# A change to a kernel

A Trainium2 kernel in Tile. Each change is traced through the code before it is run; then its result is given, and at the end why.

## The inputs

From the reference program:

~~~python
kernel_name = 'mk_xattn_seq_d2_seqx_r4_93c8c7'
~~~

The reference program's inputs, by name, type and shape:

~~~text
x: float32 [4, 512, 320]
ctx_768: float32 [4, 1601, 192]
L0_xattn_n1_g: float32 [320]
L0_xattn_n1_b: float32 [320]
L0_xattn_q1: float32 [320, 320]
L0_xattn_k1: float32 [320, 320]
L0_xattn_v1: float32 [320, 320]
L0_xattn_o1_w: float32 [320, 320]
L0_xattn_o1_b: float32 [320]
L0_xattn_n2_g: float32 [320]
L0_xattn_n2_b: float32 [320]
L0_xattn_q2: float32 [320, 320]
L0_xattn_k2: float32 [192, 320]
L0_xattn_v2: float32 [192, 320]
L0_xattn_o2_w: float32 [320, 320]
L0_xattn_o2_b: float32 [320]
L0_xattn_n3_g: float32 [320]
L0_xattn_n3_b: float32 [320]
L0_xattn_ff_w1: float32 [320, 2560]
L0_xattn_ff_b1: float32 [2560]
L0_xattn_ff_w2: float32 [1280, 320]
L0_xattn_ff_b2: float32 [320]
L1_xattn_n1_g: float32 [320]
L1_xattn_n1_b: float32 [320]
L1_xattn_q1: float32 [320, 320]
L1_xattn_k1: float32 [320, 320]
L1_xattn_v1: float32 [320, 320]
L1_xattn_o1_w: float32 [320, 320]
L1_xattn_o1_b: float32 [320]
L1_xattn_n2_g: float32 [320]
L1_xattn_n2_b: float32 [320]
L1_xattn_q2: float32 [320, 320]
L1_xattn_k2: float32 [192, 320]
L1_xattn_v2: float32 [192, 320]
L1_xattn_o2_w: float32 [320, 320]
L1_xattn_o2_b: float32 [320]
L1_xattn_n3_g: float32 [320]
L1_xattn_n3_b: float32 [320]
L1_xattn_ff_w1: float32 [320, 2560]
L1_xattn_ff_b1: float32 [2560]
L1_xattn_ff_w2: float32 [1280, 320]
L1_xattn_ff_b2: float32 [320]
~~~

## The kernel

This version passes the check below. Parts that the changes do not touch are left out, as marked.

~~~python
from collections import deque
from contextlib import ExitStack
import concourse.bass as bass
import concourse.tile as tile
from concourse import mybir
from concourse.masks import make_identity
from concourse._compat import with_exitstack
F32 = mybir.dt.float32
F32R = mybir.dt.float32r
I32 = mybir.dt.int32
AF = mybir.ActivationFunctionType
ALU = mybir.AluOpType
AX = mybir.AxisListType
PSUM = bass.MemoryType.PSUM
B, N, D = 4, 512, 320
S2, CTX = 1601, 192
H, DH = 20, 16
FF = 4 * D
L = 2
EPS = 1e-5
P = 128
NQ = N // P
G, HG = 5, 4
GD = HG * DH
SLOT = 32
GT = GD // SLOT
VW = DH + 1
NC2 = (S2 + P - 1) // P
DK = [(0, 0, 112), (1, 112, 112), (2, 224, 96)]
HK = [(0, 0, P), (1, P, 96), (2, P + 96, 96)]
CK = [(0, 0, 96), (1, 96, 96)]
KB = CTX // 32
RUN = NC2 * 32
TOK = S2 + 1
HALF = TOK // 2
WIDTHS = [RUN - 32 + max(0, min(32, S2 - (NC2 - 1) * P - 32 * i)) for i in range(4)]
WIDTHS[3] += TOK - S2
# ... lines 38 to 44 stand in the diff
REST = D - 2 * P
DB = D // SLOT
NAMES = (
    "n1_g n1_b q1 k1 v1 o1_w o1_b n2_g n2_b q2 k2 v2 o2_w o2_b n3_g n3_b ff_w1 ff_b1 ff_w2 ff_b2"
).split()
def slices(n, k):
    out, at = [], 0
    for i in range(k):
        w = n // k + (i < n % k)
        out.append((at, w))
# ... lines 55 to 58 left out
def kernel_body(ctx: ExitStack, tc: tile.TileContext, x, context, ws, out):
    nc = tc.nc
    dma = nc.sync.dma_start
    const = ctx.enter_context(tc.tile_pool(name="const", bufs=1))
    wpool = ctx.enter_context(tc.tile_pool(name="weights", bufs=1))
    one = ctx.enter_context(tc.tile_pool(name="one", bufs=1))
    two = ctx.enter_context(tc.tile_pool(name="two", bufs=2))
    three = ctx.enter_context(tc.tile_pool(name="three", bufs=3))
    shared = ctx.enter_context(tc.tile_pool(name="shared", bufs=1))
# ... lines 68 to 78 left out
    columns_of = const.tile([P, NC2 * H * VW + SLOT - VW], F32, name="vals")
    nc.gpsimd.memset(columns_of, 1.0)
    vals = columns_of[:, : NC2 * H * VW].rearrange("p (c h w) -> p c h w", h=H, w=VW)
    nmax = [const.tile([P, HG * NQ], F32, name=f"nmax{i}") for i in range(2)]
# ... lines 83 to 89 left out
    room = {"turn": 0, "first": 0}
    def take_rooms(l):
        room["layer"] = l
        for i in range(1, 3):
            kbuf[i] = shared.tile([P, KW], F32R, tag=f"kT{i}", name=f"kT{i}")
        qbuf[3] = shared.tile([P, 2, N], F32R, tag="rests", name="q3")
        free = shared.tile([P, NHC * D], F32, tag="second", name="stages")
        at = 0
        def part(n):
            nonlocal at
            at += n
            return free[:, at - n : at]
        room["low"], room["high"] = part(HALF), part(HALF)
        room["in"] = [part(2 * CTX).rearrange("p (c d) -> p c d", d=CTX) for _ in range(2)]
        room["turned"] = [part(2 * CTX).rearrange("p (k w) -> p k w", k=KB) for _ in range(2)]
        room["context"] = [
# ... lines 106 to 113 stand in the diff
    xs = [const.tile([P, NQ, D], F32, name=f"x{b}") for b in range(B)]
    loaded = {}
    def load_x(b):
        src = x[b].rearrange("(c p) d -> p c d", p=P)
        def part(t):
            dma(out=xs[b][:, t], in_=src[:, t])
            loaded[b] = clock["round"] if t == NQ - 1 else 1 << 30
        return [lambda t=t: part(t) for t in range(NQ)]
# ... lines 122 to 126 left out
    w1 = wpool.tile([P, 2, 2 * FF], F32, name="w1")
    w1_flat = w1.rearrange("p k f -> p (k f)")
    wk2 = w1_flat[:96, : 2 * D].rearrange("p (k d) -> p k d", d=D)
    b1 = wpool.tile([P, 2 * NHC], F32, name="b1")
# ... lines 131 to 133 left out
    loads = deque()
# ... lines 135 to 137 left out
    def load_rows(t, w, chunks):
        return [
            lambda k=k, at=at, n=n: dma(out=t[:n, k], in_=w[at : at + n, :].rearrange("(k d) c -> d k c", d=SLOT))
            for k, at, n in chunks
        ]
    def load_columns(t, v, chunks):
        with nc.allow_non_contiguous_dma(reason="a vector's elements go to partitions"):
            for k, at, n in chunks:
                dma(out=t[:n, k : k + 1], in_=v[at : at + n].rearrange("(k d o) -> d k o", d=SLOT, o=1))
    def load_row(t, v):
        dma(out=t, in_=v.rearrange("(o d) -> o d", o=1).to_broadcast([P, D]))
# ... lines 149 to 153 left out
    def load_norm(l, i):
        for t, v in ((lng[i], ws[l][f"n{i + 1}_g"]), (lnb[i], ws[l][f"n{i + 1}_b"])):
            load_columns(t, v, FK if i == 2 else HK)
            if i == 2:
                for half in range(2):
                    load_columns(t[half * REST :], v, [(2, 2 * P, REST)])
# ... lines 160 to 163 left out
    def load_out(l, name):
        return [
            lambda k=k, at=at, n=n: dma(
# ... lines 167 to 170 left out
    def load_cross(l):
        def rows(t, w):
            return [
                lambda k=k: dma(out=t[:96, k], in_=w[k * 96 : (k + 1) * 96, :].rearrange("(k d) c -> d k c", d=32))
# ... lines 175 to 182 left out
    def load_ff(l):
        def small():
            load_norm(l, 2)
            with nc.allow_non_contiguous_dma(reason="a vector's elements go to partitions"):
                dma(out=b1, in_=ws[l]["ff_b1"].rearrange("(c p) -> p c", p=P))
        def last_rows(half):
            dma(
                out=room["w1r"][half * REST : (half + 1) * REST, :],
                in_=ws[l]["ff_w1"][2 * P :, half * FF : (half + 1) * FF].rearrange("(k d) f -> d k f", d=SLOT),
# ... lines 192 to 202 stand in the diff
                out=w1[:, k, c : c + n],
# ... lines 204 to 210 stand in the diff
            self.l, self.kind, self.b, self.g = l, kind, b, g
            self.cross = kind == "cross"
            self.nkeys = S2 if self.cross else N
            self.nch = (self.nkeys + P - 1) // P
            self.moves = {"k": deque(), "q": deque()}
            self.moving = {"k": 0, "q": 0}
            self.open = 6 if self.cross else 3
# ... lines 218 to 223 left out
            self.steps = 2 * self.nch if kind != "ff" else 2 * NHC + NQ
            self.before = None
            self.others = []
            self.early = False
            self.own = {}
            self.pairs = self.hT = self.kvT = None
        @property
        def kT(self):
            return kbuf[(1, 0, 2)[self.m % 3] if self.cross else 2 * (self.m % 4 == 3)]
        @property
        def q(self):
            if not self.cross and self.m % 4 == 3:
                return kbuf[2][:, N : 3 * N].rearrange("p (e n) -> p e n", e=2)
            return qbuf[3 if self.early else self.m % 3 if self.cross else self.m % 4]
        def places(self):
            if self.cross:
                k = (1, 0, 2)[self.m % 3]
                return {("k", 0, i) for i in range(3)} if k == 0 else {("k", k)}, {("q", 3 if self.early else self.m % 3)}
            i = self.m % 4
            return ({("k", 2)}, {("k", 2)}) if i == 3 else ({("k", 0, i)}, {("q", i)})
        def is_free(self, what):
            owned = self.cross or self.m % 4 == 3
            return (not owned or room.get("layer") == self.l) and all(v.scored == v.nch for v in self.others[what])
        def keys(self, rows, c):
            r = min(P, self.nkeys - c * P)
            at = self.k0 + c * P
            return self.kT[rows, at : at + r]
    units = []
    for l in range(L):
        for kind in ("self", "cross"):
            for b in range(B):
                for g in range(G):
                    units.append(Unit(l, kind, b, g))
        for b in range(B):
            units.append(Unit(l, "ff", b, 0))
    at = 0
    for i, u in enumerate(units):
# ... lines 261 to 263 left out
    attn = [u for u in units if u.kind != "ff"]
    for i, u in enumerate(attn):
        u.n = i
        u.before = attn[i - 1] if i else None
        u.m = (i % (2 * B * G)) % (B * G)
        u.early = u.cross and u.m == 0
        u.k0 = 0 if u.cross or u.m % 4 == 3 else u.m % 4 * N
        mine = [v for v in attn[:i] if v.l == u.l]
# ... lines 272 to 279 stand in the diff
    start = {"on": True}
    NB = 8
    HELD = float("inf")
    expect = {"pe": 0.0, "act": 0.0, "dve": 0.0}
    bank_free = [0.0] * NB
    bank_of = {}
    def bank(name):
        i = min(range(NB), key=lambda i: bank_free[i])
        assert bank_free[i] < HELD, name
        t = psum.tile([P, 512], F32, tag=f"bank{i}", name=name)
        bank_of[id(t)] = [i, t, bank_free[i], 0.0]
        bank_free[i] = HELD
        return t
    def written(us, *tiles):
        expect["pe"] = max([expect["pe"]] + [bank_of[id(t)][2] + 0.05 for t in tiles]) + us
        for t in tiles:
            bank_of[id(t)][3] = expect["pe"] + 0.17
    def busy(engine, us, *tiles):
        expect[engine] = max([expect[engine]] + [bank_of[id(t)][3] + 0.05 for t in tiles]) + us
        for t in tiles:
            bank_free[bank_of[id(t)][0]] = expect[engine] + 0.09
    def warm(n):
        ps = bank("wps")
        for _ in range(n):
            nc.tensor.matmul(ps[:, : 4 * P], lhsT=ident, rhs=fill, start=True, stop=True)
        written(0.86 * n, ps)
        busy("act", 0.0, ps)
    def yes():
        return True
    def add(chain, cost, f, due, ready=yes, soon=yes):
        chains[chain].append((cost if isinstance(cost, tuple) else (cost,), due, ready, soon, f))
    def late_by(n):
        if clock["tiles"] is None or sum(chains[n][0][0]) < 0.1:
            return 0
        return 0 if (n in ALIKE) == clock["tiles"] else 3
    def pick():
        heads = [
            (q[0][1] + late_by(n), n)
            for n, q in chains.items()
            if q and q[0][2]() and q[0][3]() and (q[0][0][0] != LIGHT or clock["lights"])
        ]
        return min(heads)[1] if heads else None
    def run(chain):
        costs, _, ready, _, f = chains[chain].popleft()
        assert ready(), chain
        f()
        clock["credit"] -= sum(costs)
    def pace():
        todo = []
        for q in chains.values():
            due = 1 << 30
            for costs, d, *_ in reversed(q):
                due = min(due, d)
                todo.append((due, sum(costs)))
        most = total = 0.0
        for due, cost in sorted(todo):
# ... lines 336 to 344 left out
    def steps(beside, lights=1):
        tick()
        clock["lights"] = lights
        clock["tiles"] = True if beside is None else None
        done = 0
        while True:
            name = pick()
            if name is None:
                break
            cost = sum(chains[name][0][0])
            if cost >= 0.1:
                share = (2.2, 1.1) if beside else (9.0, 9.0) if beside is False else (0.5, 0.75, 1.5)
                least = cost * share[done] if done < len(share) else 3.0
                if clock["credit"] < (3.0 if beside is False else least):
                    break
                done += 1
                if clock["tiles"] is not None:
                    clock["tiles"] = name in ALIKE
            run(name)
            if cost == LIGHT:
                clock["lights"] -= 1
        clock["tiles"] = None
        carry()
    def until(test, name):
        while not test():
            assert chains[name], name
            run(name)
    def guess_root(var):
        a, h, y, z = (two.tile([P, NQ], F32, tag=f"root{i}", name=f"root{i}") for i in range(4))
# ... lines 374 to 379 left out
        eng.tensor_scalar(h, a, -0.5, None, ALU.mult)
        return h, y, z
    def better_root(h, y, z):
        eng = nc.vector if start["on"] else nc.gpsimd
        eng.tensor_tensor(z, y, y, ALU.mult)
        eng.tensor_tensor(z, z, h, ALU.mult)
# ... lines 386 to 393 stand in the diff
    def add_norm(l, b, i, put, done, due):
        xb = xs[b]
        s = {}
        def stats(t):
            if t == 0:
                hn_used.append(b)
                s["mv"] = two.tile([P, NQ, 2], F32, tag="mv", name="mv")
            st = three.tile([P, 6], F32, tag="st6", name="st6")
            nc.vector.bn_stats(st, xb[:, t, :])
            nc.vector.bn_aggr(s["mv"][:, t, :], st)
            busy("dve", 0.65)
        def root(step):
# ... lines 406 to 408 left out
            for _ in range(step + 1):
                better_root(*s["root"])
            s["round"] = clock["round"]
        def normalise(t):
            if t == 0:
                s["turned"] = one.tile([P, DB, NQ, SLOT], F32, tag="hturned", name="hturned")
            s["hn"] = one.tile([P, D], F32, tag="hn", name="hn")
            nc.vector.tensor_scalar(
                s["hn"], xb[:, t, :], s["mv"][:, t, 0:1], s["rstd"][:, t : t + 1], ALU.subtract, ALU.mult,
            )
            busy("dve", 0.4)
        def blocks(t):
            nc.vector.transpose(s["turned"][:, :, t, :], s["hn"])
            busy("dve", 0.45)
            s["round"] = clock["round"]
# ... lines 424 to 446 stand in the diff
            if t == 0:
                s["hn"] = one.tile([P, DB, NQ, SLOT], F32, tag="hturned", name="hturned").rearrange("p k t w -> p (k t w)")
            for k, at, n in HK:
                w = n // SLOT
                nc.vector.tensor_scalar(
                    s["hn"][:, t * D + at : t * D + at + n].rearrange("p (d k) -> p k d", k=w),
                    xb[:, t, at : at + n].rearrange("p (k d) -> p k d", k=w),
                    s["mv"][:, t, 0:1], s["rstd"][:, t : t + 1], ALU.subtract, ALU.mult,
                )
            busy("dve", 0.45)
            s["round"] = clock["round"]
        def turn(k, at, n):
            if k == 0:
                place()
            ps = bank("hps")
            for t in range(NQ):
                nc.tensor.transpose(ps[:n, t * P : (t + 1) * P], s["hn"][:, t * D + at : t * D + at + n], ident)
            written(0.5, ps)
            busy("act", 0.7, ps)
            to = s["hT"][:n, k].rearrange("p (i t w) -> p t i w", t=NQ, w=SLOT)
            src = ps[:n].rearrange("p (t i w) -> p t i w", t=NQ, w=SLOT)
            if start["on"] and k == 1:
                nc.vector.tensor_scalar(to, src, lng[i][:n, k : k + 1], lnb[i][:n, k : k + 1], ALU.mult, ALU.add)
            else:
                nc.scalar.activation(to, src, AF.Identity, bias=lnb[i][:n, k : k + 1], scale=lng[i][:n, k : k + 1])
# ... lines 472 to 487 stand in the diff
        for step in range(2):
            add(
                "norm", 0.0 if step else LIGHT, lambda step=step: root(step), due - ahead - 18 + step, yes,
                (lambda: clock["round"] > s["round"]) if step else yes,
# ... lines 492 to 526 stand in the diff
        c0, n = CGRP[i]
        t = room["in"][room["turn"] % 2]
        room["turn"] += 1
        rows = min(S2, (c0 + n) * P) - c0 * P
        full = rows // P
        if full:
            dma(
                out=t[:, :full, :],
                in_=context[b, c0 * P : (c0 + full) * P, :].rearrange("(c p) d -> p c d", p=P),
            )
        if rows % P:
            nc.vector.memset(t[rows % P // SLOT * SLOT :, full, :], 0.0)
            dma(out=t[: rows % P, full, :], in_=context[b, (c0 + full) * P : S2, :])
        ctx_in[b, i] = t, clock["round"]
    saved = [dram.tile([P, KB, RUN], F32, name=f"ctxT{b}") for b in range(B)]
    users = []
    o_way = [dram.tile([SLOT, H, N], F32, name=f"oway{i}") for i in range(2)]
    r_way = [dram.tile([H, N], F32, name=f"rway{i}") for i in range(2)]
    def add_turned(b, due, gap):
        s = {}
        def turn(i):
            c0, n = CGRP[i]
            t, _ = ctx_in.pop((b, i))
            s[i] = room["turned"][i % 2]
            for c in range(n):
                nc.vector.transpose(s[i][:, :, c * 32 : (c + 1) * 32], t[:, c, :])
                busy("dve", 0.3)
            if i + 2 < len(CGRP):
                load_context(b, i + 2)
            s["round"] = clock["round"]
        def save(i):
            c0, n = CGRP[i]
            dma(out=saved[b][:, :, c0 * 32 : (c0 + n) * 32], in_=s[i][:, :, : n * 32])
        for i in range(len(CGRP)):
            at = due - gap * (len(CGRP) - i)
            add("context", LIGHT, lambda i=i: turn(i), at, yes, lambda i=i: clock["round"] >= ctx_in[b, i][1] + 4)
            add("context", 0.0, lambda i=i: save(i), at + 1, yes, lambda: clock["round"] >= s["round"] + 1)
    def add_context(b, put, due, free):
        s = {}
        def load(k):
            if k == 0:
                s["cT"] = room["context"][b % 2]
            for i, (at, w) in enumerate(BANDS):
                dma(
# ... lines 571 to 574 left out
        def later(n):
            return lambda: clock["round"] >= s["round"] + n
        for k in range(2):
            add("context", 0.0, lambda k=k: load(k), due - 14 + 2 * k, free if k == 0 else yes, later(2) if k else yes)
        add("context", 0.0, lambda: put(s), due - 2, yes, later(5))
    def lead(u):
        if u.i == 0:
            return 0
        return units[u.i - (AHEAD - 1 if u.early else 2 if u.m == 0 else 1)].start
    def tiles_of(n):
        return [(f, min(SLOT, n - f)) for f in range(0, n, SLOT)]
    held = {"open": 0, "written": 0, "read": 0}
    errands = deque()
    pending = {"q": 0, "k": 0}
    movers = []
    def carry():
        room = 4
        for _, what, u in sorted(movers):
            todo = u.moves[what]
            while todo and todo[0][1]() and clock["round"] >= u.moving[what] + todo[0][2] and room > 0:
                room -= 2
                todo.popleft()[0]()
            if not todo:
# ... lines 598 to 603 stand in the diff
    def add_proj(u):
        chain = "early" if u.early else "proj"
        due = lead(u) - (9 if u.cross else 24)
        keys_due = due - 10 if u.cross else due
        first = units[u.i - u.g]
        if u.g == 0:
            def done_with(v):
                return v.made["kv"] == G and v.vmade[1] == v.nch
            if u.cross and not u.early:
                def free():
                    return u.b < 2 or done_with(units[u.i - 2 * G])
                add_context(u.b, lambda s: u.own.update(kv=s["cT"]), keys_due - 2, free)
            def hold_context():
# ... lines 617 to 623 stand in the diff
            if u.cross:
                add(chain, 0.0, hold_context, keys_due - 2, yes, lambda: "kv" in u.own)
            else:
                add(chain, 0.0, hold, due - 4, yes, lambda: "h" in u.own)
        def staged():
            users.append(u)
            return (two.tile([P, N], F32, tag=n, name=n) for n in ("low", "high"))
        def move(of, pairs, may, gap=0):
            def f():
                pending[of] -= 1
                u.moving[of] = clock["round"]
                for to, src in pairs():
                    queue = nc.sync
                    if start["on"]:
                        queue = (nc.sync, nc.scalar)[room["first"] % 2]
                        room["first"] += 1
                    queue.dma_start(out=to.bitcast(F32), in_=src)
                u.open -= 1
                if not u.open:
                    u.when = -9 if start["on"] else clock["round"]
            pending[of] += 1
            u.moves[of].append((f, may, gap))
            u.moving[of] = clock["round"]
            if (u.i, of, u) not in movers:
                movers.append((u.i, of, u))
# ... lines 649 to 652 left out
        def move_queries(high, low, cols, may, gap):
            for e in range(2):
                move(
                    "q", lambda e=e: [(u.q[(e + h) % 2 :: 2, e, cols], t) for h, t in enumerate((high, low))],
                    may, 0 if e else gap,
                )
        def both(part):
            w = N // 2
            at = part * w
            ps = bank("qkps")
            written(1.4, ps)
# ... lines 664 to 720 left out
        def keys_of_context(part):
# ... lines 722 to 739 left out
            def half(i):
                to = u.kT[:, i * HALF : (i + 1) * HALF]
# ... lines 742 to 768 left out
    def add_values(u):
        parts_k = CK if u.cross else HK
        wv = wv2 if u.cross else wv1
        def values(i, c):
# ... lines 773 to 799 left out
    def max_pairs(u):
        full = u.nkeys // 512
# ... lines 802 to 806 left out
        def full_two(heads, t, s):
            pss = []
# ... lines 809 to 817 left out
            if ns == 1:
                to = u.nm.rearrange("p (j t) -> p j t", t=NQ)[:, :, t]
            else:
                to = u.pm[:, t, :, s]
# ... lines 822 to 826 left out
        def rest_two(heads):
            pss = []
# ... lines 829 to 860 left out
    def max_end(u):
        parts = two.tile([P, SLOT], F32, tag="parts", name="parts")
# ... lines 863 to 866 left out
        turned = two.tile([P, SLOT], F32, tag="turned", name="turned")
# ... lines 868 to 870 left out
        def rows():
            for i in range(P // SLOT):
                part = slice(i * SLOT, (i + 1) * SLOT)
# ... lines 874 to 879 left out
    def add_finish(u):
# ... lines 881 to 883 left out
        def turn():
            way = o_way[u.b % 2]
            dma(out=way[:, u.g * HG : (u.g + 1) * HG].rearrange("s j n -> j s n"), in_=u.o)
            if u.g == G - 1:
                held["written"] += 1
                errands.append((clock["round"] + 3, yes, sums))
# ... lines 890 to 902 left out
        def read():
# ... lines 904 to 906 left out
            way, part = o_way[u.b % 2], {}
            def load(k, at, n):
                heads = slice(at // DH, (at + n) // DH)
                part[k] = two.tile([P, N], F32, tag="rT", name="rT")
# ... lines 911 to 916 left out
            def divide(k, n):
# ... lines 918 to 920 left out
            first, second, third = DK
# ... lines 922 to 926 left out
        def project(aT, t, part):
            cols = slice(part * D // 2, (part + 1) * D // 2)
# ... lines 929 to 960 left out
    def round_of(products):
        free = [0] * HG
        slots = {}
        for rows, passes, then, tiles, take in [f() for f in products]:
            at = max(free[j] for j in rows)
            for i, p in enumerate(passes):
                slots.setdefault(at + i, []).append((p, None if i else take, then if i == len(passes) - 1 else None, tiles))
            for j in rows:
                free[j] = at + len(passes)
        expect["pe"] += 0.11
        for at in sorted(slots):
            for _, take, _, tiles in slots[at]:
                if take:
                    take()
                    expect["pe"] = max([expect["pe"]] + [bank_of[id(t)][2] + 0.05 for t in tiles])
            expect["pe"] += 0.228
            for p, _, then, tiles in slots[at]:
                p()
                if then:
                    for t in tiles:
                        bank_of[id(t)][3] = expect["pe"] + 0.17
            for _, _, then, _ in slots[at]:
                if then:
                    then()
        expect["pe"] += 0.1
    def main(u, give, nxt):
        pr, raised = {}, {}
        def score(c, j):
            r = min(P, u.nkeys - c * P)
            rows = slice(j * SLOT, (j + 1) * SLOT)
            own = []
# ... lines 992 to 1006 left out
        last = nxt is None or nxt.kind == "ff"
        def values(c):
            r = min(P, u.nkeys - c * P)
            if u.g in (0, 2):
                until(lambda: units[u.i - u.g].vmade[u.g // 2] > c, "values")
            ps = bank("av")
            for j in range(HG):
                head = (c * H + u.g * HG + j) * VW
                nc.tensor.matmul(
                    ps[j * SLOT : (j + 1) * SLOT, :],
                    lhsT=columns_of[:r, head : head + SLOT],
                    rhs=pr.pop((c, j))[:r, :],
# ... lines 1019 to 1023 left out
            written(1.0, ps)
            busy("dve" if last else "act", 0.52, ps)
            if c == 0:
                u.o = two.tile([P, N], F32, tag="o", name="o")
                (nc.vector.tensor_copy if last else nc.scalar.copy)(u.o, ps)
            elif last:
# ... lines 1030 to 1034 left out
            if c == u.nch - 1:
                add_finish(u)
        for c in range(u.nch):
            extra = []
            if last:
                round_of([lambda j=j: score(c, j) for j in range(HG)])
                tick()
            else:
                products = []
                for odd in range(2):
                    if odd:
                        tick()
                    pair, rounds = give(2 * c + odd)
                    extra += rounds
# ... lines 1049 to 1058 stand in the diff
                    run(pick())
                round_of(e)
            if not last and c == u.nch - 3:
                max_reduce(nxt)
                max_end(nxt)
            if loads:
                loads.popleft()()
# ... lines 1066 to 1072 stand in the diff
            else:
                def done(u=u):
# ... lines 1075 to 1080 stand in the diff
            nonlocal done
            if room:
                for extra in give(done, True)[1]:
                    round_of(extra)
            done += n
            if done == u.steps - 1 and nxt is not None and nxt.kind != "ff":
                max_reduce(nxt)
                max_end(nxt)
            steps(True)
            for _ in range(n - 1):
                steps(False)
        if u.b == 0:
            take_hidden()
        hid = [t[:, i, :] for t in room["hid"] for i in range(3)]
# ... lines 1095 to 1112 stand in the diff
                for i, ps in enumerate(pss[e]):
                    rows = slice(i * REST, (i + 1) * REST)
                    nc.tensor.matmul(
                        ps,
                        lhsT=w1r[rows, (c + e) * P : (c + e + 1) * P],
                        rhs=natural(u.hT[rows, 2]),
                        start=ahead,
                        stop=not ahead,
                    )
                written(0.86, *pss[e])
        def gate(c, pss):
            gl = prs.tile([P, N], F32, tag="pr", name="gl")
            nc.scalar.activation(gl, pss[1], AF.Gelu, bias=b1[:, NHC + c : NHC + c + 1])
            nc.vector.scalar_tensor_tensor(hid[c], pss[0], b1[:, c : c + 1], gl, ALU.add, ALU.mult)
            busy("act", 0.6, pss[1])
            busy("dve", 0.66, pss[0])
# ... lines 1129 to 1149 stand in the diff
        for t in range(NQ):
            ps = bank("yps")
            for c in range(NHC):
                nc.tensor.matmul(
                    ps[:, :D],
                    lhsT=hid[c][:, t * P : (t + 1) * P],
                    rhs=w2[:, c, :],
                    start=(c == 0),
                    stop=(c == NHC - 1),
                )
            nc.vector.tensor_tensor(xs[u.b][:, t, :], ps[:, :D], xs[u.b][:, t, :], ALU.add)
            written(5.4, ps)
            busy("dve", 0.45, ps)
            if u.l == L - 1:
# ... lines 1164 to 1170 stand in the diff
            b = u.b + 1 if u.cross else 0
            if u.l == 0:
                load_context(b, 0)
                load_context(b, 1)
                if u.cross:
                    add_turned(b, u.start + 46, 6)
        if u.kind == "self" and u.m == 0 and u.l:
# ... lines 1178 to 1185 stand in the diff
            add_context(0, lambda s: units[u.i - u.m + B * G].own.update(kv=s["cT"]), u.start + 36, yes)
    def after(u):
        stage[u.b] += 1
        if u.b == B - 1:
            load_bias(u.l, ("self", "cross", "ff").index(u.kind) + 2)
            if u.kind == "self":
                loads.extend(load_out(u.l, "o2_w"))
            if u.kind == "cross" and u.l + 1 < L:
                loads.extend(load_out(u.l + 1, "o1_w"))
            if u.l + 1 < L:
                if u.kind == "ff":
                    loads.extend(load_cross(u.l + 1))
                elif u.kind == "self":
                    loads.extend(load_self(u.l + 1))
    def left(v):
        return sum(map(len, v.pairs))
    def at_hand(v):
        return v.when is not None and clock["round"] >= v.when + 4
    def at_once(v):
        chain = "early" if v.early else "proj"
        while not v.keyed:
            if not chains[chain][0][2]():
                for w in attn:
                    for todo in w.moves.values():
                        while todo and todo[0][1]():
                            todo.popleft()[0]()
            run(chain)
        for todo in v.moves.values():
            while todo:
                assert todo[0][1]()
                todo.popleft()[0]()
    def giver(u):
        ahead, coming = [], []
        for v in units[u.i + 1 : u.i + AHEAD + 1]:
            if v.kind == "ff":
                break
            coming.append(v)
            if v.i <= u.i + 2 and (v.i == u.i + 1 or u.kind != "ff") or v.early:
                ahead.append(v)
# ... lines 1225 to 1227 left out
        last = clock["round"]
        def give(h, alone=False):
# ... lines 1230 to 1232 left out
            last = clock["round"]
# ... lines 1234 to 1274 left out
    add_proj(units[0])
    warm(5)
    until(lambda: not chains["proj"], "proj")
    at_once(units[0])
    add_proj(units[1])
    add_values(units[0])
    run("proj")
    run("proj")
    for _ in range(2 * NQ + 2):
        run("norm")
    at_once(units[1])
    add_proj(units[2])
    first = units[0]
    first.pairs = max_pairs(first)
    for chain in ("proj", "proj", "values", None):
        round_of(first.pairs[0].popleft() + first.pairs[1].popleft())
        if chain:
            run(chain)
    at_once(units[2])
    run("values")
    max_reduce(first)
    max_end(first)
    loads.extend(load_x(2))
    for fs in (load_out(0, "o1_w"), load_x(3), load_cross(0)):
        loads.extend(fs)
    second = units[1]
    second.pairs = max_pairs(second)
    for _ in range(2):
        round_of(second.pairs[0].popleft() + second.pairs[1].popleft())
        run("values")
        run("values")
    start["on"] = False
    clock["credit"] = 0.0
    for u in units[3:SOON]:
        add_proj(u)
    for i, u in enumerate(units):
        nxt = units[i + 1] if i + 1 < len(units) else None
        before(u)
        if u.kind == "ff":
# ... lines 1314 to 1320 stand in the diff
            if v is not None and v.kind != "ff" and k == (SOON if not v.cross else AHEAD if v.early else 3):
                add_proj(v)
                if v.g == 0:
                    add_values(v)
        (ff_main if u.kind == "ff" else main)(u, giver(u), nxt)
_INS = ["x", "ctx_768"] + [f"L{l}_xattn_{n}" for l in range(L) for n in NAMES]
def kernel(**inputs):
# ... lines 1328 to 1334 left out
    for name in _INS:
        a = _np.ascontiguousarray(inputs[name])
        arrays[f"in_{name}_dram"] = a
        args[name] = nc.dram_tensor(
            f"in_{name}_dram", a.shape, _mybir.dt.from_np(a.dtype), kind="ExternalInput"
        ).ap()
    y = nc.dram_tensor("out_0_dram", (B, N, D), F32, kind="ExternalOutput").ap()
# ... lines 1342 to 1346 left out
~~~

## The check

Each version is built for the chip and then run in the instruction-level simulator with its race detector on. The run must end, and the outputs must be finite and agree with the reference within bounds. A version can fail by a data race, a semaphore race, a deadlock, NaN or inf, wrong values, a read of memory that it has not written, or a refusal by the build. The simulator fills memory that was never written with NaN and refuses most reads of bytes that still belong to an earlier tile. Tile gives a tile its slot at its first write; tiles of one tag take their slots in the order in which the code first writes them, while other ready work may be reordered; a deadlock over slots is found when the kernel is built.

## Change 1, to the kernel above

~~~diff
--- before.py
+++ after.py
@@ -38,7 +38,7 @@
 BANDS = [(sum(WIDTHS[:i]), w) for i, w in enumerate(WIDTHS)]
 KW = NC2 * P
 NHC = FF // P
-AHEAD = 8
+AHEAD = 10
 GAP = 3
 PARTS = [(0, 2 * HG), (2 * HG, H)]
 FK = [(0, 0, P), (1, P, P)]
@@ -106,8 +106,9 @@
             w1_flat[:96, 2 * D : 2 * D + 2 * TOK].rearrange("p (k w) -> p k w", k=2),
             one.tile([96, 2, TOK], F32, tag="ctxT", name="ctxT"),
         ]
+    def take_rests():
+        room["w1r"] = shared.tile([P, FF], F32, tag="rests", name="w1r")
     def take_weights():
-        room["w1r"] = shared.tile([P, FF], F32, tag="rests", name="w1r")
         room["w2"] = shared.tile([P, NHC, D], F32, tag="second", name="w2")
     def take_hidden():
         room["hid"] = [shared.tile([P, 3, N], F32, tag=f"kT{i}", name=f"hid{i}") for i in range(1, 3)]
@@ -192,11 +193,11 @@
             )
         second = ws[l]["ff_w2"].rearrange("(c p) f -> p c f", p=P)
         return (
-            [small]
-            + [lambda half=half: last_rows(half) for half in range(2)]
-            + [lambda c=c: dma(out=room["w2"][:, c], in_=second[:, c]) for c in range(NHC)]
+            [small],
+            [lambda half=half: last_rows(half) for half in range(2)],
+            [lambda c=c: dma(out=room["w2"][:, c], in_=second[:, c]) for c in range(NHC)],
         )
-    def load_first(l):
+    def load_first(l, cols):
         n = 2 * FF // 5
         return [
             lambda k=k, at=at, c=c: dma(
@@ -204,7 +205,7 @@
                 in_=ws[l]["ff_w1"][at : at + P, c : c + n].rearrange("(k d) f -> d k f", d=SLOT),
             )
             for k, at, _ in FK
-            for c in range(0, 2 * FF, n)
+            for c in (i * n for i in cols)
         ]
     class Unit:
         def __init__(self, l, kind, b, g):
@@ -272,8 +273,8 @@
         u.others = [
             {w for p in u.places()[k] for w in [v for v in mine if p in v.places()[0] | v.places()[1]][-1:]} for k in range(2)
         ]
-    chains = {n: deque() for n in ("divide", "project", "norm", "context", "early", "proj", "values")}
-    clock = {"round": 0, "credit": 0.0, "lights": 0, "tiles": None}
+    chains = {n: deque() for n in ("divide", "project", "norm", "scale", "context", "early", "proj", "values")}
+    clock = {"round": 0, "credit": 0.0, "lights": 0, "tiles": None, "ff": False}
     ALIKE = ("project", "early", "proj", "values")
     LIGHT = 0.01
     stage = [0] * B
@@ -386,8 +387,9 @@
         eng.tensor_scalar(z, z, 1.5, None, ALU.add)
         eng.tensor_tensor(y, y, z, ALU.mult)
     hn_used = []
-    EARLIER = 10
-    FIRST = 2
+    EARLIER = 14
+    LANDS = (4, 2)
+    bands = deque()
     readers = []
     def may_overwrite():
         return len(readers) < 2 or readers[-2]()
@@ -424,23 +426,26 @@
         def place():
             s["hT"] = two.tile([P, 3, N], F32, tag="hT", name="hT")
             readers.append(done)
-        def move(part):
-            if part == 0:
-                place()
-            k, k0, n, to = parts[part]
-            for band in range(P // SLOT):
-                dma(
-                    out=s["hT"][to : to + n, k, band * P : (band + 1) * P],
-                    in_=s["turned"][band * SLOT : (band + 1) * SLOT, k0 : k0 + n // SLOT].rearrange("p k t w -> p k (t w)"),
-                )
-            s["round"] = clock["round"]
-            if part == len(parts) - 1:
-                hn_used.pop()
+        def move(part, band):
+            k, k0, n, to = part
+            dma(
+                out=s["hT"][to : to + n, k, band * P : (band + 1) * P],
+                in_=s["turned"][band * SLOT : (band + 1) * SLOT, k0 : k0 + n // SLOT].rearrange("p k t w -> p k (t w)"),
+            )
+            moved[k] = clock["round"]
+            left[0] -= 1
+            if not left[0]:
+                hn_used.remove(b)
+        def spread():
+            place()
+            for part in parts:
+                for band in range(P // SLOT):
+                    bands.append((clock["round"] + 1, lambda part=part, band=band: move(part, band)))
         def affine(k, n):
             nc.gpsimd.tensor_scalar(
                 s["hT"][:n, k], s["hT"][:n, k], lng[i][:n, k : k + 1], lnb[i][:n, k : k + 1], ALU.mult, ALU.add,
             )
-            s["round"] = clock["round"]
+            s["scaled"] = clock["round"]
         def biased(t):
             nc.gpsimd.tensor_tensor(xb[:, t, :], xb[:, t, :], brow[(3 * l + i) % 2], ALU.add)
         def plain(t):
@@ -472,16 +477,21 @@
             if k == 2:
                 for t in range(NQ):
                     biased(t)
-                hn_used.pop()
+                hn_used.remove(b)
                 put(s["hT"])
-        first = i == 0 and b < FIRST
-        ahead = 0 if first else EARLIER
+        first = i == 0 and b < 2 and l == 0 or i == 1 and b == 0
+        ahead = 0 if first or i == 2 else EARLIER
         parts = [(0, 0, P, 0), (1, 4, 96, 0), (2, 7, 96, 0)]
         if i == 2:
             parts = [(0, 0, P, 0), (1, 4, P, 0), (2, 8, REST, 0), (2, 8, REST, REST)]
-        for t in range(NQ):
+        left, moved = [len(parts) * P // SLOT], {}
+        def later(n, key="round"):
+            return lambda: clock["round"] >= s[key] + n
+        def together(f):
+            return [lambda ts=ts: [f(t) for t in ts] for ts in (((0, 1), (2, 3)) if i == 2 else ((0,), (1,), (2,), (3,)))]
+        for t, f in enumerate(together(stats)):
             add(
-                "norm", LIGHT, lambda t=t: stats(t), due - ahead - 22 + t,
+                "norm", LIGHT, f, due - ahead - 22 + t,
                 (lambda: stage[b] == 3 * l + i and not hn_used and b in loaded) if t == 0 else yes,
                 (lambda: b == 0 or clock["round"] >= loaded[b] + 5) if t == 0 else yes,
             )
@@ -492,35 +502,36 @@
             )
         if first:
             for t in range(NQ):
-                add(
-                    "norm", LIGHT, lambda t=t: plain(t), due - 13 + t, yes,
-                    yes if t else lambda: clock["round"] >= s["round"] + 1,
-                )
+                add("norm", LIGHT, lambda t=t: plain(t), due - 13 + t, yes, yes if t else later(1))
             for k, at, n in HK:
                 add(
-                    "norm", 0.58, lambda k=k, at=at, n=n: turn(k, at, n), due - 6 + 2 * k, yes,
-                    lambda: clock["round"] >= s["round"] + 1,
+                    "norm", 0.58, lambda k=k, at=at, n=n: turn(k, at, n), due - 6 + 2 * k,
+                    may_overwrite if k == 0 else yes, later(1),
                 )
             return
+        for t, f in enumerate(together(lambda t: (normalise(t), blocks(t)))):
+            add("norm", LIGHT, f, due - ahead - 13 + t, yes, yes if t else later(1))
+        add("norm", 0.0, spread, due - ahead - 6, may_overwrite, later(1))
+        def there(k):
+            return lambda: k in moved and (k < 2 or not left[0])
+        def landed(k):
+            return lambda: clock["round"] >= moved[k] + LANDS[i == 2] and clock["round"] > s.get("scaled", 0)
+        for k, n in enumerate((P, P, P) if i == 2 else (P, 96, 96)):
+            add("scale", 0.0, lambda k=k, n=n: affine(k, n), due - 6 + k, there(k), landed(k))
+        add("scale", 0.0, lambda: put(s["hT"]), due - 2, yes, later(1, "scaled"))
         for t in range(NQ):
-            both = (lambda t: (normalise(t), blocks(t)),) if i == 2 else (normalise, blocks)
-            for j, f in enumerate(both):
-                add(
-                    "norm", LIGHT, lambda t=t, f=f: f(t), due - ahead - 15 + 2 * t + j, yes,
-                    yes if t or j else lambda: clock["round"] >= s["round"] + 1,
-                )
-        for part in range(len(parts)):
             add(
-                "norm", 0.0, lambda part=part: move(part), due - ahead - 6,
-                yes if part else may_overwrite, yes if part else lambda: clock["round"] >= s["round"] + 1,
+                "scale", 0.0, lambda t=t: (biased(t), s.update(scaled=clock["round"])), due - 2 + t, yes,
+                later(1, "scaled"),
             )
-        def apart(n):
-            return lambda: clock["round"] >= s["round"] + n
-        for k, n in enumerate((P, P, P) if i == 2 else (P, 96, 96)):
-            add("norm", 0.0, lambda k=k, n=n: affine(k, n), due - ahead + k, yes, apart(1 if k else 3))
-        add("norm", 0.0, lambda: put(s["hT"]), due - 4, yes, apart(1))
-        for t in range(NQ):
-            add("norm", 0.0, lambda t=t: (biased(t), s.update(round=clock["round"])), due - 4 + t, yes, apart(1))
+    def until_normed(test):
+        while not test():
+            if chains["scale"] and chains["scale"][0][2]():
+                run("scale")
+            elif bands:
+                bands.popleft()[1]()
+            else:
+                run("norm")
     CGRP = [(c0, min(2, NC2 - c0)) for c0 in range(0, NC2, 2)]
     ctx_in = {}
     def load_context(b, i):
@@ -598,6 +609,10 @@
                 movers.remove((u.i, what, u))
         while errands and room > 0 and clock["round"] >= errands[0][0] and errands[0][1]():
             errands.popleft()[2]()
+        few = 6 if clock["ff"] else min(room + 1, 3)
+        while bands and few > 0 and clock["round"] >= bands[0][0]:
+            bands.popleft()[1]()
+            few -= 1
     def split(low, high):
         nc.gpsimd.tensor_copy(high.bitcast(F32R), low)
         nc.gpsimd.tensor_tensor(low, low, high, ALU.subtract)
@@ -617,7 +632,7 @@
                 until(lambda: "kv" in u.own, "context")
                 u.kvT = u.own["kv"]
             def hold():
-                until(lambda: "h" in u.own, "norm")
+                until_normed(lambda: "h" in u.own)
                 u.hT = u.own["h"]
                 if not u.cross:
                     u.kvT = u.own["h"]
@@ -1049,10 +1064,15 @@
                     products += [lambda j=j: score(c, j) for j in ((2, 3) if odd else (0, 1))] + pair
                 round_of(products)
             u.scored = c + 1
-            if extra:
+            if extra and u.cross:
                 round_of(extra[0])
             flush()
             late.append(lambda c=c: values(c))
+            if extra and not u.cross:
+                round_of(extra[0])
+            if last and c == u.nch - 1:
+                for _ in range(4):
+                    begin(units[u.i + 1])
             steps(None, 1 if extra or c == u.nch - 1 else 2)
             for i, e in enumerate(extra[1:]):
                 if i and next_cost() is not None:
@@ -1066,7 +1086,7 @@
     ff_read = []
     norms = deque(u for u in units if u.g == 0)
     def add_norms(i):
-        while norms and norms[0].i <= i + (1 if norms[0].kind == "ff" else AHEAD + 1 if norms[0].early else 8):
+        while norms and norms[0].i <= i + ((1 if norms[0].b else 3) if norms[0].kind == "ff" else AHEAD + 1 if norms[0].early else 8):
             u = norms.popleft()
             if u.kind == "ff":
                 add_norm(u.l, u.b, 2, lambda t, u=u: setattr(u, "hT", t), lambda u=u: u in ff_read, u.start - 4)
@@ -1075,6 +1095,29 @@
                     return u.made["q"] == G and (u.cross or u.made["k"] == G and u.vmade[1] == u.nch)
                 due = lead(u) - (10 if u.cross else 28)
                 add_norm(u.l, u.b, int(u.cross), lambda t, u=u: u.own.update(h=t), done, due)
+    def natural(tokens):
+        return tokens.rearrange("p (i t w) -> p t i w", t=NQ, w=SLOT)
+    def first_layer(u, c, i, k, ps, start, stop):
+        nc.tensor.matmul(
+            ps,
+            lhsT=w1[:, k, i * FF + c * P : i * FF + (c + 1) * P],
+            rhs=natural(u.hT[:, k]),
+            start=start,
+            stop=stop,
+        )
+    ORDER = (NHC - 2,) + tuple(range(0, NHC - 2, 2))
+    begun = []
+    def begin(u):
+        if len(begun) == 2 * len(FK):
+            return
+        i, k = divmod(len(begun), len(FK))
+        if k == 0:
+            until_normed(lambda: u.hT is not None)
+            begun.append(bank("fps"))
+        else:
+            begun.append(begun[-1])
+        first_layer(u, ORDER[0], i, k, begun[-1], k == 0, False)
+        written(0.86, begun[-1])
     def ff_main(u, give, nxt):
         done = 0
         def beside(room, n):
@@ -1095,18 +1138,10 @@
         hc = one.tile([P, NHC - 6, N], F32, tag="ctxT", name="hid")
         hid += [hc[:, i, :] for i in range(NHC - 6)]
         w1r, w2 = room["w1r"], room["w2"]
-        def natural(tokens):
-            return tokens.rearrange("p (i t w) -> p t i w", t=NQ, w=SLOT)
         def full(c, pss, ahead):
             for i, ps in enumerate(pss):
                 for k, at, n in FK:
-                    nc.tensor.matmul(
-                        ps,
-                        lhsT=w1[:, k, i * FF + c * P : i * FF + (c + 1) * P],
-                        rhs=natural(u.hT[:, k]),
-                        start=ahead and k == 0,
-                        stop=not ahead and k == 1,
-                    )
+                    first_layer(u, c, i, k, ps, ahead and k == 0, not ahead and k == 1)
             written(1.71 * len(pss), *pss)
         def rests(c, pss, ahead):
             for e in range(2):
@@ -1129,21 +1164,25 @@
         def banks():
             return [[bank("fps") for _ in range(2)] for _ in range(2)]
         pss = None
-        for c in range(0, NHC, 2):
+        for j, c in enumerate(ORDER):
             ahead = pss is not None
+            some = []
             if not ahead:
                 beside(True, 2)
-                pss = banks()
+                some = begun[:: len(FK)]
+                begun.clear()
+                pss = [some, [bank("fps") for _ in range(2)]] if some else banks()
             for e in range(2):
                 if e or ahead:
                     beside(ahead and not e, 2)
-                full(c + e, pss[e], not ahead)
+                if e or not some:
+                    full(c + e, pss[e], not ahead)
             these, pss = pss, None
             if not ahead:
                 rests(c, these, False)
-                if c + 2 < NHC:
+                if j + 1 < len(ORDER):
                     pss = banks()
-                    rests(c + 2, pss, True)
+                    rests(ORDER[j + 1], pss, True)
             for e in range(2):
                 gate(c + e, these[e])
         ff_read.append(u)
@@ -1164,7 +1203,7 @@
                 dma(out=out[u.b, t * P : (t + 1) * P, :], in_=xs[u.b][:, t, :])
             beside(True, 1)
         after(u)
-    EARLY = 7
+    EARLY = 6
     SOON = 5
     def before(u):
         if u.kind == "cross" and u.g == 1 and u.b + 1 < B or u.kind == "self" and u.m == EARLY - 2:
@@ -1178,8 +1217,13 @@
             take_rooms(u.l)
         if u.kind == "cross" and u.m == B * G - 1:
             take_weights()
-            second = load_ff(u.l)
-            loads.extend(second[:1] + load_first(u.l) + second[1:])
+            loads.extend(load_first(u.l, (0, 1, 3)) + load_ff(u.l)[2])
+        if u.kind == "cross" and u.m == B * G - 3:
+            take_rests()
+            small, rests, _ = load_ff(u.l)
+            loads.extend(small + rests)
+        if u.kind == "cross" and u.m == B * G - 2:
+            loads.extend(load_first(u.l, (4, 2)))
         if u.kind == "self" and u.m == EARLY:
             if u.l == 0:
                 add_turned(0, u.start + 22, 2)
@@ -1314,7 +1358,8 @@
             flush()
             now(loads)
             loads.clear()
-            until(lambda: u.hT is not None, "norm")
+            until_normed(lambda: u.hT is not None)
+        clock["ff"] = u.kind == "ff"
         add_norms(i)
         for k in (3, SOON, AHEAD):
             v = units[i + k] if i + k < len(units) else None
~~~

### Trace

1. Hunks in order.
- `AHEAD` 8 to 10: `lead`, `add_norms`, `giver`, early `add_proj`.
- `take_rests` split from `take_weights`: `w1r`, tag "rests" (shared with `q3`).
- `load_ff` returns three lists; `load_first(l, cols)` loads chosen 512-column pieces of `w1`.
- New chain "scale", `clock["ff"]`.
- `EARLIER` 14, `LANDS`, `bands`; `FIRST` removed.
- `move` is now one DMA per band; `spread` queues them; `hn_used.remove(b)`; `s["scaled"]`.
- `first` redefined; `together`; `affine`, `put`, `biased` move to "scale"; `until_normed`.
- `carry` drains `bands`; `hold` uses `until_normed`.
- `main`: `extra[0]` reordered; `begin` called four times on the last chunk.
- `add_norms`: ff of batch 0 is added three units ahead.
- `natural`, `first_layer`, `ORDER`, `begun`, `begin`: PSUM tags `bank{i}`.
- `ff_main` follows `ORDER`.
- `EARLY` 6; weight loads spread over m = 17, 18, 19.
- The main loop sets `clock["ff"]`.

2. Constants. FF = 1280, NHC = 10, `ORDER` = (8, 0, 2, 4, 6). TOK = 1602, NC2 = 13, B*G = 20. `w1_flat` has 5120 columns: k = 0 is [0, 2560), k = 1 is [2560, 5120). `wk2` is [0, 640) and `room["context"][0]` is [640, 3844).

3. `load_first` coverage. n = 512, and pieces (4, 2) at m = 18 plus (0, 1, 3) at m = 19 make all five, for both k. The ten `w2` loads, `small` and both `last_rows` halves are each queued once. Nothing is dropped.

4. Do the earlier `w1` writes overwrite live context or `wk2`?
- At m = 18 the flat ranges are [2048, 2560), [1024, 1536), [4608, 5120) and [3584, 4096). None touches `wk2`; three touch `context[0]`.
- `s["cT"] = room["context"][b % 2]` puts batches 0 and 2 there, so the last users are m = 10..14. m = 15..19 use the `ctxT` tile.
- Batch 2's readers were traced long before: their mains ended by m = 14.
- Piece 0, which covers `wk2`, waits for `before` of m = 19. The keys of m = 19 were added at m = 16 (k = 3). The line forcing them before its scores is left out, as before the change.
- The split spares `wk2` exactly.

5. Has `begin` its weights in trace order? It runs in main of m = 19 (`last` is true, since `nxt.kind == "ff"`) at c = 12.
- With `ORDER[0]` = 8, i = 0 reads columns [1024, 1152), in piece 2. i = 1 reads 1280 + 1024 = [2304, 2432), in piece 4.
- These four DMAs were queued at m = 18. `loads.popleft()()` runs once per chunk, 13 per cross unit. m = 17 adds 3 loads and m = 18 adds 4, so all are traced during m = 18 at the latest.
- m = 19 adds 6 + 10 = 16 loads; the remainder go through `now(loads)` before `ff_main`.
- Chunk 9 reads [1152, 1280) and [2432, 2560), the same pieces.

6. `small` moves to m = 17. It writes `lng[2]`, `lnb[2]` and `b1`. Their readers are `affine` with i = 2 and `gate` of the previous layer, all traced long before. The first new reader is `affine` of ff batch 0. `add_norms` adds that norm at i = ff − 3, which is m = 17, but `stats` needs `stage[b] == 3*l + 2` and the scale steps follow `spread`. `small` is popped on the first chunks of m = 17 if the queue is otherwise empty, well before the band moves. The old order popped it at m = 19, so the write precedes the read by the round gaps alone, with a wide margin.

7. Tag "rests". `q3` serves only `u.early` (cross m = 0) through `qbuf[3]`; self units with m % 4 == 3 use `kbuf[2]`. Its reads end at cross m = 0, and `w1r` is first written at m = 17. The slot is free. In the next layer `q3` is written after the ff units, because `is_free` demands `room.get("layer") == self.l`. With AHEAD 10, early `add_proj` comes at self m = 10, after `take_rooms` at m = 0.

8. PSUM flags in `begin`.
- Call 1: i = 0, k = 0, new bank A, start True.
- Call 2: k = 1, `begun[-1]` = A, start False.
- Call 3: new bank B, start True. Call 4: B again.
- `begun` = [A, A, B, B] and `begun[::2]` = [A, B].
- In `ff_main` j = 0, `ahead` is False, `full(8)` is skipped and `full(9, pss[1], True)` starts fresh banks. `rests(8, these, False)` has `start=False, stop=True` and closes all four.
- `rests(ORDER[1]=0, pss, True)` starts the next four; j = 1 completes them through `full(..., False)`. j = 2 and 3 repeat this for c = 2 and 4, and j = 4 (c = 6) has no look-ahead.
- The Trainium skill, "PSUM — Partial Sum Buffer", says a first matmul clears the written bits only of its own bank. A and B stay `HELD` until `gate`, so no other start lands in them.
- At peak, `these` and `pss` hold 8 banks, equal to NB. The pending `values(12)` bank is released by `flush()` before `ff_main`.
- For ff batches 1..3, `begun` is empty and `banks()` is used.

9. Band moves against `hturned` (one slot). `stats(0)` of the next norm needs `not hn_used`, and `hn_used.remove(b)` happens only after the last band. Every reader of the old tile is therefore traced before the new tile's first write. `left` = 3·128//32 = 12, or 16 for i = 2, matching the queued moves.

10. Is `affine` traced before its bands? `there(k)` is true after the first band of part k for k < 2.
- In paced running `landed(k)` adds `moved[k] + 4` rounds (2 for ff). `moved[k]` is refreshed by each band. A gap long enough needs `carry` to move no band for that many rounds. `few` is `min(room + 1, 3)`; the loop stops reducing `room` at 0, giving `few` ≥ 1, and ff rounds allow 6. The lines of `tick` are left out.
- In `until_normed`, `run("scale")` checks only `ready`, ignoring `landed`. After `spread`, one band is popped, `0 in moved` holds, and `affine(0)` runs over all 512 columns with three bands untraced. It would read unwritten `hT`, and the later bands would land unscaled.
- This arises only if a forced call meets partly moved bands.

11. Which forced calls can meet that state?
- Startup: `first` covers l = 0, b = 0 and 1, which use no bands. The six `stats`/`root` steps plus four `plain` match the ten `run("norm")` calls.
- `hold` is gated by `"h" in u.own`; the forcing paths `until` and `at_once` come from lines partly left out.
- `begin`: ff batch 0's norm has two to three cross units of about 26 rounds each, so it is probably finished.
- ff batches 1..3: the norm is added in the iteration of the previous ff, of 24 steps, with due `u.start - 4`. It needs 2 stats, 2 roots, 2 normalise steps and `spread` (about 8 rounds), 16 bands at 6 per round (3 rounds), then landings. `together`, `LANDS[1] = 2` and `few = 6` shorten this path. It fits in 24 rounds provided `hn_used` is empty early. After all bands are moved forcing is harmless.

12. `may_overwrite` on `turn(0)` guards the `hT` slot for the new `first` cases. In the norms moved by bands, `brow` reads in `biased` follow `put` in one chain; the earlier reading of `xb` by `normalise` precedes them in trace order.

13. Weighing. Weight pieces, accumulation flags and slot reuse close on printed lines. The riskiest access is `affine` on `s["hT"][:n, k]` under `until_normed`. It is closed only by timing: `landed(k)` in paced rounds and `few = 6 if clock["ff"]`. A miss would show as a read of unwritten memory. The round counts favour completion before forcing, so a pass is the forecast, with that read as the main alternative.

Verdict before the run: it passes the check (chance of passing: 66 in 100).

### Result

The version read memory that it had not written, or went out of bounds.

~~~text
RuntimeError: Attempt to read data for sbuf tensor hT_21789 (id: 1958) accessed memory that's potentially conflicting with
  - hT_13174 (line 427, id: 1185)
~~~

## Trying a fix

Step 10 found it: `there(k)` accepts a part's first band. Thus `affine` reads columns of hT_21789 that still belong to hT_13174, whose line 427 is `place`'s allocation. Readiness must cover the whole part, for paced and forced calls alike; bands leave in part order.

~~~diff
--- before.py
+++ after.py
@@ -514,5 +514,5 @@
         add("norm", 0.0, spread, due - ahead - 6, may_overwrite, later(1))
         def there(k):
-            return lambda: k in moved and (k < 2 or not left[0])
+            return lambda: k + 1 in moved or not left[0]
         def landed(k):
             return lambda: clock["round"] >= moved[k] + LANDS[i == 2] and clock["round"] > s.get("scaled", 0)
~~~

The queue holds parts 0, 1, 2 in order, so a band of part k + 1 proves that part k is fully written in trace order; part 2 still waits for `left[0]` to reach zero. `until_normed` keeps popping bands until then, so no new deadlock is expected. Scaling may start a few rounds later. The main remaining risk is a second fault hidden behind this one, such as `biased` left pending in its separate chain. Chance of passing: 77 in 100.

The patched version passed the check.

The run confirms that waiting for the whole part is enough for this check; the patched version was not run on a chip. It cures the fault and keeps the per-band DMAs. `affine` on part 0 or 1 now also waits until the next part's first band is issued, one band more than needed; a count of bands per part would be exact. No run shows `biased` to be faulty.

## Why change 1 failed

The rule is the checker's: most reads of bytes still owned by an earlier tile are refused, and this one was. Before the change, `move(part)` issued all four bands at once, ahead of `affine` in one chain.

The ff norm of batch 0 is the likely reader, by the paced path. It runs inside cross `main`, where each chunk has a `tick()`, then `steps` with another `tick()`, the picks and one `carry()`. That is two rounds per carry if `tick`, whose lines are left out, advances the round and moves no band; `2 * self.nch` agrees. There `clock["ff"]` is false, so `few` is at most 3, while `LANDS[i == 2]` is 2. A carry at round R moves at most bands 0 to 2, and at R + 2 `affine(0)` can be traced before band 3, columns [384, 512).

By the code a chip is harmed too (not run): the late DMA overwrites those columns without `lng` and `lnb` applied.

The trace in hindsight. Step 10 saw the early readiness, then closed the paced path: "A gap long enough needs `carry` to move no band for that many rounds" and "This arises only if a forced call meets partly moved bands." It assumed one `carry()` per round, and it read "2 for ff" together with "ff rounds allow 6". The landing gap follows the norm's `i == 2`, whereas `few` follows `clock["ff"]` of the running unit.

Step 6 had already placed the ff norm of batch 0 at m = 17, a cross unit. Counting ticks per carry there against four bands would have shown the gap. Step 11 asked of that norm only whether it finished before `begin`. Step 13 was right that only timing guards this read, but wrong to lean on `few = 6`, which does not apply to a norm that runs in a cross unit.

`until_normed` stays in the patched version, where `there(k)` for parts 0 and 1 holds only once the part's last band is issued. Since that closes both paths, the runs do not show which of them failed.

The counts in steps 2 to 5 and 8 hold on recount, except that step 4's piece 0 is [0, 512) and covers only part of `wk2` at [0, 640); piece 1 covers the rest and also waits for m = 19.

To carry over. When one step that wrote a whole tile is split into queued pieces, check that the reader's readiness test depends on the last piece. If a delay in rounds stands in for that, count rounds per drain call and pieces per drain in every kind of unit where the step can run, and look for forced calls that skip the delay.
